# A change to a kernel

A Trainium2 kernel in Tile for eight cores. Each change is traced through the code before it is run; then its result is given, and at the end why.

## The reference

~~~python
import numpy as np
import jax
import jax.numpy as jnp
def _softmax(x, axis=-1):
    return jax.nn.softmax(x, axis=axis)
def _gelu(x):
    return jax.nn.gelu(x, approximate=True)
def _silu(x):
    return jax.nn.silu(x)
def _sigmoid(x):
    return jax.nn.sigmoid(x)
def _layernorm(x, axis=-1, eps=1e-05):
    m = jnp.mean(x, axis=axis, keepdims=True)
    v = jnp.var(x, axis=axis, keepdims=True)
    return (x - m) / jnp.sqrt(v + eps)
def _scatter_add(tgt, idx, src, axis=0):
    return tgt.at[idx].add(src)
def _segment_sum(src, seg, n):
    return jax.ops.segment_sum(src, seg, n)
kernel_name = 'mk_prb_d1_jaxref_r8_2f543c'
def setup_float32(seed: int=0):
    np.random.seed(seed)
    _w = jnp.asarray
    def _L0_attn_setup():
        import jax, jax.numpy as jnp
        import numpy as np
        B, S, HID = (2, 256, 256)
        NH, NKV, HD = (32, 4, 128)
        EPS = 1e-06
        ROPE_THETA = 1000000.0
        def _rms_norm(x, w):
            xf = x.astype(jnp.float32)
            var = jnp.mean(xf * xf, axis=-1, keepdims=True)
            return (w * (xf * jax.lax.rsqrt(var + EPS))).astype(x.dtype)
        def _rope_tables(seq_len, head_dim, dtype):
            inv_freq = 1.0 / ROPE_THETA ** (jnp.arange(0, head_dim, 2, dtype=jnp.float32) / head_dim)
            t = jnp.arange(seq_len, dtype=jnp.float32)
            freqs = jnp.outer(t, inv_freq)
            emb = jnp.concatenate([freqs, freqs], axis=-1)
            return (jnp.cos(emb).astype(dtype), jnp.sin(emb).astype(dtype))
        def _rotate_half(x):
            x1, x2 = jnp.split(x, 2, axis=-1)
            return jnp.concatenate([-x2, x1], axis=-1)
        def _apply_rope(q, k, cos, sin):
            cos = cos[None, None, :, :]
            sin = sin[None, None, :, :]
            q = q * cos + _rotate_half(q) * sin
            k = k * cos + _rotate_half(k) * sin
            return (q, k)
        key = jax.random.key(0)
        ks = jax.random.split(key, 7)
        s = 0.02
        return {'hidden_states': jax.random.normal(ks[0], (B, S, HID), jnp.float32), 'Wq': jax.random.normal(ks[1], (HID, NH * HD), jnp.float32) * s, 'Wk': jax.random.normal(ks[2], (HID, NKV * HD), jnp.float32) * s, 'Wv': jax.random.normal(ks[3], (HID, NKV * HD), jnp.float32) * s, 'Wo': jax.random.normal(ks[4], (NH * HD, HID), jnp.float32) * s, 'q_norm_w': jnp.ones((HD,), jnp.float32), 'k_norm_w': jnp.ones((HD,), jnp.float32)}
    _L0_attn_in = _L0_attn_setup()
    def _L0_ffn_setup():
        import jax, jax.numpy as jnp
        import numpy as np
        BF16 = jnp.bfloat16
        E4M3 = jnp.float8_e4m3fn
        FEATURES = 256
        HIDDEN = 1024
        B, S = (4, 256)
        def _qdot(x, w, out_dtype=BF16):
            return jnp.dot(x.astype(E4M3), w.astype(E4M3), preferred_element_type=out_dtype)
        key = jax.random.key(0)
        k1, k2, k3 = jax.random.split(key, 3)
        x = jax.random.normal(k1, (B, S, FEATURES), dtype=BF16)
        w_gating = jax.random.normal(k2, (2, FEATURES, HIDDEN), dtype=jnp.float32) / np.sqrt(FEATURES)
        w_linear = jax.random.normal(k3, (HIDDEN, FEATURES), dtype=jnp.float32) / np.sqrt(HIDDEN)
        return {'x': x, 'w_gating': w_gating, 'w_linear': w_linear}
    _L0_ffn_in = _L0_ffn_setup()
    _d = {'L0_attn_hidden_states': _L0_attn_in['hidden_states'], 'L0_attn_Wq': _L0_attn_in['Wq'], 'L0_attn_Wk': _L0_attn_in['Wk'], 'L0_attn_Wv': _L0_attn_in['Wv'], 'L0_attn_Wo': _L0_attn_in['Wo'], 'L0_attn_q_norm_w': _L0_attn_in['q_norm_w'], 'L0_attn_k_norm_w': _L0_attn_in['k_norm_w'], 'L0_ffn_w_gating': _L0_ffn_in['w_gating'], 'L0_ffn_w_linear': _L0_ffn_in['w_linear']}
    _x0 = _d['L0_attn_hidden_states']
    _d['L0_attn_hidden_states'] = jax.random.normal(jax.random.fold_in(jax.random.key(0), 1), (4, 512, 256), dtype=_x0.dtype)
    del _x0
    return _d
def reference_float32(L0_attn_hidden_states, L0_attn_Wq, L0_attn_Wk, L0_attn_Wv, L0_attn_Wo, L0_attn_q_norm_w, L0_attn_k_norm_w, L0_ffn_w_gating, L0_ffn_w_linear):
    def _L0_attn_ref(hidden_states, Wq, Wk, Wv, Wo, q_norm_w, k_norm_w):
        import jax, jax.numpy as jnp
        import numpy as np
        B, S, HID = (2, 256, 256)
        NH, NKV, HD = (32, 4, 128)
        EPS = 1e-06
        ROPE_THETA = 1000000.0
        def _rms_norm(x, w):
            xf = x.astype(jnp.float32)
            var = jnp.mean(xf * xf, axis=-1, keepdims=True)
            return (w * (xf * jax.lax.rsqrt(var + EPS))).astype(x.dtype)
        def _rope_tables(seq_len, head_dim, dtype):
            inv_freq = 1.0 / ROPE_THETA ** (jnp.arange(0, head_dim, 2, dtype=jnp.float32) / head_dim)
            t = jnp.arange(seq_len, dtype=jnp.float32)
            freqs = jnp.outer(t, inv_freq)
            emb = jnp.concatenate([freqs, freqs], axis=-1)
            return (jnp.cos(emb).astype(dtype), jnp.sin(emb).astype(dtype))
        def _rotate_half(x):
            x1, x2 = jnp.split(x, 2, axis=-1)
            return jnp.concatenate([-x2, x1], axis=-1)
        def _apply_rope(q, k, cos, sin):
            cos = cos[None, None, :, :]
            sin = sin[None, None, :, :]
            q = q * cos + _rotate_half(q) * sin
            k = k * cos + _rotate_half(k) * sin
            return (q, k)
        b, s, _ = hidden_states.shape
        scaling = HD ** (-0.5)
        q = (hidden_states @ Wq).reshape(b, s, NH, HD)
        k = (hidden_states @ Wk).reshape(b, s, NKV, HD)
        v = (hidden_states @ Wv).reshape(b, s, NKV, HD)
        q = _rms_norm(q, q_norm_w)
        k = _rms_norm(k, k_norm_w)
        q = jnp.transpose(q, (0, 2, 1, 3))
        k = jnp.transpose(k, (0, 2, 1, 3))
        v = jnp.transpose(v, (0, 2, 1, 3))
        cos, sin = _rope_tables(s, HD, q.dtype)
        q, k = _apply_rope(q, k, cos, sin)
        groups = NH // NKV
        k = jnp.repeat(k, groups, axis=1)
        v = jnp.repeat(v, groups, axis=1)
        scores = jnp.einsum('bhqd,bhkd->bhqk', q, k) * scaling
        causal = jnp.tril(jnp.ones((s, s), bool))
        scores = jnp.where(causal[None, None], scores, jnp.finfo(scores.dtype).min)
        attn = jax.nn.softmax(scores.astype(jnp.float32), axis=-1).astype(q.dtype)
        out = jnp.einsum('bhqk,bhkd->bhqd', attn, v)
        out = jnp.transpose(out, (0, 2, 1, 3)).reshape(b, s, NH * HD)
        return out @ Wo
    def _L0_ffn_ref(x, w_gating, w_linear):
        import jax, jax.numpy as jnp
        import numpy as np
        BF16 = jnp.bfloat16
        E4M3 = jnp.float8_e4m3fn
        FEATURES = 256
        HIDDEN = 1024
        B, S = (4, 256)
        def _qdot(x, w, out_dtype=BF16):
            return jnp.dot(x.astype(E4M3), w.astype(E4M3), preferred_element_type=out_dtype)
        ff_gate = _qdot(x, w_gating[0])
        gate_value = jax.nn.gelu(ff_gate)
        ff1 = _qdot(x, w_gating[1])
        activations = gate_value * ff1
        outputs = _qdot(activations, w_linear)
        return outputs
    x = L0_attn_hidden_states
    xn = _layernorm(x, axis=-1)
    x = x + _L0_attn_ref(xn, L0_attn_Wq, L0_attn_Wk, L0_attn_Wv, L0_attn_Wo, L0_attn_q_norm_w, L0_attn_k_norm_w) + _L0_ffn_ref(xn, L0_ffn_w_gating, L0_ffn_w_linear)
    return x
_drawn_inputs = setup_float32
def setup_float32(seed=0):
    import zlib
    import numpy as np
    out = dict(_drawn_inputs(seed))
    spreads = {'L0_attn_q_norm_w': (1.0, 0.6), 'L0_attn_k_norm_w': (1.0, 0.6)}
    factors = {}
    for name, (base, spread) in spreads.items():
        noise = np.random.default_rng([zlib.crc32(name.encode()), seed]).standard_normal(out[name].shape)
        drawn = base * np.exp(spread * noise) if base else spread * noise
        out[name] = jnp.asarray(drawn.astype(out[name].dtype))
    for name, factor in factors.items():
        out[name] = (out[name] * factor).astype(out[name].dtype)
    return out
def setup_inputs():
    return {k: jnp.asarray(v).astype(jnp.bfloat16) for k, v in setup_float32(0).items()}
def reference(**inputs):
    out = reference_float32(**{k: v.astype(jnp.float32) for k, v in inputs.items()})
    return jax.tree.map(lambda v: v.astype(jnp.bfloat16), out)
~~~

## The kernel

This version passes the check below. Parts that the changes do not touch are left out, as marked.

~~~python
from contextlib import ExitStack
import ml_dtypes
import numpy as np
import concourse.tile as tile
from concourse import bass, mybir
from concourse.replica_groups import CoreAddress, get_dma_mask_from_physical, logical_to_physical_core_id
BF = mybir.dt.bfloat16
F32 = mybir.dt.float32
U16 = mybir.dt.uint16
I32 = mybir.dt.int32
ALU = mybir.AluOpType
ACTF = mybir.ActivationFunctionType
ET = mybir.EngineType
P = 128
NT = 4
# ... lines 16 to 32 left out
def _rope():
    inv = (1.0 / 1000000.0 ** (np.arange(0, 128, 2, dtype=np.float32) / 128)).astype(np.float32)
    f = np.outer(np.arange(512, dtype=np.float32), inv).astype(np.float32)
    e = np.concatenate([f, f], -1).T
# ... lines 37 to 45 left out
def kernel(tc: tile.TileContext, ins: dict, outs: list) -> None:
# ... lines 47 to 49 left out
    V, S, G, T, SP = nc.vector, nc.scalar, nc.gpsimd, nc.tensor, nc.sync
    with ExitStack() as ctx:
        cctx = ExitStack()
        cst = ctx.enter_context(tc.tile_pool(name="cst", bufs=1))
        wk = ctx.enter_context(tc.tile_pool(name="wk", bufs=2))
        psQ = ctx.enter_context(tc.tile_pool(name="psQ", bufs=2, space=bass.MemoryType.PSUM))
        psB = ctx.enter_context(tc.tile_pool(name="psB", bufs=1, space=bass.MemoryType.PSUM))
        psS = ctx.enter_context(tc.tile_pool(name="psS", bufs=2, space=bass.MemoryType.PSUM))
        psO = ctx.enter_context(tc.tile_pool(name="psO", bufs=1, space=bass.MemoryType.PSUM))
        psT = ctx.enter_context(tc.tile_pool(name="psT", bufs=1, space=bass.MemoryType.PSUM))
# ... lines 60 to 63 left out
        wv_sb = c([P, 2, 256], BF, "wv_sb")
        rp = c([P, 2, 512], BF, "rp")
        wrow = c([1, 2, 256], BF, "wrow")
        warm = c([P, 512], BF, "warm")
        one = c([1, 1], BF, "one")
# ... lines 69 to 75 left out
        wf = c([P, 4], F32, "wf")
        epsc = c([P, 2], F32, "epsc")
        tabs = [c([P, 2, 512], BF, "tab0"), c([P, 2, 512], BF, "tab1")]
# ... lines 79 to 82 left out
        xT = c([P, 2, 512], BF, "xT")
        xqT = c([P, 2, 512], BF, "xqT")
        kf = c([P, 2, 512], BF, "kf")
        rk = c([P, 2, 4], F32, "rk")
        v1 = c([P, NT, 2, 130], BF, "v1")
        wgq = c([P, 4, 512], BF, "wgq")
        wgm = c([P, 4, 512], BF, "wgm")
        wlq = c([P, 1024], BF, "wlq")
        wlm = c([P, 1024], BF, "wlm")
        gl = c([P, 4, 512], BF, "gl")
        ab = c([P, 4, 512], BF, "ab")
        am = c([P, 4, 512], BF, "am")
# ... lines 95 to 104 left out
        recs = c([P, 16, 4], F32, "recs")
        mines = {qt: c([P, 256], BF, f"mine{qt}") for qt in range(NT)}
        recvs = {qt: c([P, 8, 256], BF, f"recv{qt}") for qt in range(NT)}
# ... lines 108 to 111 left out
        for qt in range(NT - 1, -1, -1):
            for u4 in range(4):
                units.append(dict(kind="q", qt=qt, u4=u4, g=u4 // 2))
        NU = len(units)
        def get(i):
            return units[i] if 0 <= i < NU else None
        def pe_proj(u):
            ps = u["ps"] = psQ.tile([P, 512], F32, name="qps", tag="qps")
            if u["kind"] == "k":
                for k in range(2):
                    T.matmul(ps[:], wk_sb[:, k, u["g"] * P : (u["g"] + 1) * P], xT[:, k, :], start=(k == 0), stop=(k == 1))
            else:
                qt = u["qt"]
                for j in range(4):
                    h = u["u4"] * 4 + j
                    for k in range(2):
                        T.matmul(ps[:, j * P : (j + 1) * P], wq_sb[:, k, h * P : (h + 1) * P], xT[:, k, qt * P : (qt + 1) * P], start=(k == 0), stop=(k == 1))
        def act_evac(u):
            u["qb"] = wk.tile([P, 512], BF, name="qb", bufs=7)
            u["sq"] = wk.tile([P, 512], BF, name="sq", bufs=4)
            u["qs"] = wk.tile([P, 512], BF, name="qs", bufs=6)
            S.copy(out=u["qb"][:], in_=u["ps"][:])
            if not u.get("pool_sq"):
                S.activation(out=u["sq"][:], in_=u["ps"][:], func=ACTF.Square)
            else:
                G.tensor_tensor(out=u["sq"][:], in0=u["qb"][:], in1=u["qb"][:], op=ALU.mult)
            if u.get("pe_swap"):
                return
            SP.dma_start(out=u["qs"][0:64, :], in_=u["qb"][64:128, :])
            SP.dma_start(out=u["qs"][64:128, :], in_=u["qb"][0:64, :])
        def tile_qb(u):
            u["qb"] = wk.tile([P, 512], BF, name="qb", bufs=7)
            return u["qb"][:]
        def tile_sq(u):
            u["sq"] = wk.tile([P, 512], BF, name="sq", bufs=4)
            return u["sq"][:]
        def tab_of(u, i):
            if u["kind"] == "k":
                return v3(tabs[1][:, i, :])
            return tabs[0][:, i, u["qt"] * P : (u["qt"] + 1) * P].unsqueeze(1).to_broadcast([P, 4, P])
        def pe_swap(u):
            u["qs"] = psS.tile([P, 512], F32, name="qsp", tag="s")
            T.matmul(u["qs"][:], swp[:], u["qb"][:], start=True, stop=True)
        def pe_ssq(u, host=None):
            if host is None:
                pool, tag = (psB, "ss") if u["kind"] == "q" else (psT, "tp")
                host = pool.tile([P, 512], F32, name="ssx", tag=tag)[:]
            u["sc"] = host[:, 300:304]
            for j in range(4):
                T.matmul(u["sc"][:, j : j + 1], u["sq"][:, j * P : (j + 1) * P], inv128[:], start=True, stop=True)
        def act_rsqrt(u):
            ln = wk.tile([P, 4], F32, name="ln")
            S.activation(out=ln[:], in_=u["sc"], func=ACTF.Ln, bias=epsc[:, 0:1])
            if u["kind"] == "k":
                dst = rk[:, u["g"], :]
            else:
                u["rq"] = wk.tile([P, 4], BF, name="rq")
                dst = u["rq"][:]
            S.activation(out=dst, in_=ln[:], func=ACTF.Exp, scale=-0.5)
        def pe_bcast(u):
            u["ss"] = psB.tile([P, 512], F32, name="ss", tag="ss")
            for j in range(4):
                T.matmul(u["ss"][:, j * P : (j + 1) * P], u["rq"][:, j : j + 1].to_broadcast([P, P]), ident[:], start=True, stop=True)
        def dve_t(u, eng=None):
            u["t"] = wk.tile([P, 512], BF, name="rt", bufs=6)
            (eng or V).tensor_tensor(out=v3(u["t"][:]), in0=v3(u["qb"][:]), in1=tab_of(u, 0), op=ALU.mult)
        def pool_u(u, eng=None):
            u["u"] = wk.tile([P, 512], BF, name="ru", bufs=4)
            (eng or G).tensor_tensor(out=v3(u["u"][:]), in0=v3(u["qs"][:]), in1=tab_of(u, 1), op=ALU.mult)
        def dve_fin(u, mid=None):
            if u["kind"] == "k":
                V.tensor_tensor(out=kf[:, u["g"], :], in0=u["t"][:], in1=u["u"][:], op=ALU.add)
                return
            V.tensor_tensor(out=u["t"][:], in0=u["t"][:], in1=u["u"][:], op=ALU.add)
            if mid:
                mid()
            u["qf"] = qfs[:, u["qt"] * 4 + u["u4"], :]
            V.tensor_tensor(out=u["qf"], in0=u["t"][:], in1=u["ss"][:], op=ALU.mult)
        def pe_s(u, kt):
            s = psS.tile([P, 512], F32, name="s", tag="s")
            u.setdefault("s", {})[kt] = s
            ks = kfn if u.get("kn") else kf
            T.matmul(s[:], ks[:, u["g"], kt * P : (kt + 1) * P], u["qf"], start=True, stop=True)
        def act_exp(u, kt):
            pt = wk.tile([P, 512], BF, name=f"pt{kt}", tag=f"pt{kt}", bufs=3)
            u.setdefault("pt", {})[kt] = pt
            sc = {} if u.get("kn") else dict(scale=rk[:, u["g"], kt : kt + 1])
            S.activation(out=pt[:], in_=u["s"][kt][:], func=ACTF.Exp, **sc)
        def pool_mask(u):
# ... lines 201 to 223 stand in the diff
                T.transpose(u["tp"][:, j, :], u["on"][:, j * P : (j + 1) * P], ident[:])
        def dve_ot(u, act=False):
            (S.copy if act else V.tensor_copy)(out=oT[:, u["u4"] * 4 : u["u4"] * 4 + 4, u["qt"] * P : (u["qt"] + 1) * P], in_=u["tp"][:])
        def y_mm(y, qt, ffn_part, heads, start, stop):
            jobs = [(act[:, m, qt * P : (qt + 1) * P], wlq[:, m * 256 : (m + 1) * 256]) for m in range(4)] if ffn_part else []
            jobs += [(oT[:, h, qt * P : (qt + 1) * P], wo_sb[:, h, :]) for h in heads]
            for i, (l, r) in enumerate(jobs):
                T.matmul(y, l, r, start=start and i == 0, stop=stop and i == len(jobs) - 1)
        def y_evac(y, qt, first=True):
            if first:
                V.scalar_tensor_tensor(out=mines[qt][:], in0=x_sb[:, qt, :], scalar=0.5, in1=y, op0=ALU.mult, op1=ALU.add)
            else:
                V.tensor_tensor(out=mines[qt][:], in0=mines[qt][:], in1=y, op=ALU.add)
        def y_out(qt, ffn_part=True, heads=range(16), first=True):
            y = psQ.tile([P, 256], F32, name="y", tag="qps")
            y_mm(y[:], qt, ffn_part, heads, True, True)
            y_evac(y[:], qt, first)
        def e4m3_m(m, src):
            V.tensor_scalar(m.bitcast(U16), src.bitcast(U16), 0x7F80, None, ALU.bitwise_and)
            V.tensor_scalar(m, m, 2.0**-6, 24.0, ALU.max, ALU.mult)
# ... lines 244 to 246 left out
        bgq, pbgq = [], []
        def quant2(pairs, pool_sub):
            for dst, src, eb, m in pairs:
                bgq.append(lambda m=m, eb=eb: V.tensor_scalar(m.bitcast(U16), eb.bitcast(U16), 0x7F80, None, ALU.bitwise_and))
            for dst, src, eb, m in pairs:
                bgq.append(lambda m=m: V.tensor_scalar(m, m, 2.0**-6, 24.0, ALU.max, ALU.mult))
            for dst, src, eb, m in pairs:
                bgq.append(lambda dst=dst, src=src, m=m: V.tensor_tensor(out=dst, in0=src, in1=m, op=ALU.add))
                if pool_sub:
                    bgq[-1].then_pool = lambda dst=dst, m=m: G.tensor_tensor(out=dst, in0=dst, in1=m, op=ALU.subtract)
            for dst, src, eb, m in pairs:
                if not pool_sub:
                    bgq.append(lambda dst=dst, src=src, m=m: V.tensor_tensor(out=dst, in0=dst, in1=m, op=ALU.subtract))
        def pop(k=1):
            for _ in range(k):
                if bgq:
                    f = bgq.pop(0)
                    f()
                    if hasattr(f, "then_pool"):
                        pbgq.append(f.then_pool)
        def xq_tr():
            tp = psT.tile([P, NT, 2, P], BF, name="tpq", tag="tp")
            for t in range(NT):
                for k in range(2):
                    T.transpose(tp[:, t, k, :], xq[:, t, k * P : (k + 1) * P], ident[:])
# ... lines 272 to 292 stand in the diff
                if rank:
                    pnc, rid, mask = _to_rank0(arm, rank)
                    cc.remote_dma(recvs[qt][:, rank, :], mines[qt][:], remote_sem=cc.sems[qt], pid=pnc, routing_id=rid, dma_engine_mask=mask)
                else:
                    total = sum(_to_rank0(arm, r)[2].bit_count() for r in range(1, 8))
                    cc.wait_entry_barrier(synchronizes=[recvs[qt][:]])
                    cc.wait_inc(cc.sems[qt], total, acquire=[recvs[qt][:]])
        def check_dens():
            V.tensor_reduce(out=ok[:, 0:1], in_=recs[:].rearrange("p u j -> p (u j)"), op=ALU.max, axis=mybir.AxisListType.X)
            V.tensor_reduce(out=ok[:, 1:2], in_=recs[:].rearrange("p u j -> p (u j)"), op=ALU.min, axis=mybir.AxisListType.X)
            V.tensor_scalar(ok[:, 2:3], ok[:, 0:1], DEN_MAX, None, ALU.is_le)
            V.scalar_tensor_tensor(out=okb[:], in0=ok[:, 1:2], scalar=1.0 / DEN_MAX, in1=ok[:, 2:3], op0=ALU.is_ge, op1=ALU.mult)
            fp = psS.tile([P, 512], F32, name="fp", tag="s")
            T.matmul(fp[0:1, 0:1], okb[:], inv128[:], start=True, stop=True)
            V.tensor_scalar(flag[:], fp[0:1, 0:1].to_broadcast([1, 16]), -128.0, 128.0, ALU.mult, ALU.add)
            cc.remote_dma_broadcast_einops(flags[:], flag[:], remote_sem=cc.sems[NT], repeat="R p f -> S p R f")
        def final(qt, rc, own=True):
            rv = rc[qt][:].rearrange("p (b two) f -> p b two f", two=2)
            fin = wk.tile([P, 4, 256], BF, name="fin")
            if own:
                V.tensor_tensor(out=fin[:, 0, :], in0=mines[qt][:], in1=rc[qt][:, 1, :], op=ALU.add)
                V.tensor_tensor(out=fin[:, 1:4, :], in0=rv[:, 1:4, 0, :], in1=rv[:, 1:4, 1, :], op=ALU.add)
            else:
                V.tensor_tensor(out=fin[:], in0=rv[:, :, 0, :], in1=rv[:, :, 1, :], op=ALU.add)
            SP.dma_start(out=out[:, qt * P : (qt + 1) * P, :].rearrange("b p f -> p b f"), in_=fin[:])
        def k_norm(g):
            rkb = wk.tile([P, 4], BF, name="rkb")
            V.tensor_copy(out=rkb[:], in_=rk[:, g, :])
            bc = psT.tile([P, 512], F32, name="bc", tag="tp")
            for j in range(4):
                T.matmul(bc[:, j * P : (j + 1) * P], rkb[:, j : j + 1].to_broadcast([P, P]), ident[:], start=True, stop=True)
            V.tensor_tensor(out=kfn[:, g, :], in0=kf[:, g, :], in1=bc[:], op=ALU.mult)
        def fallback():
            qff = qfs[:].rearrange("p u n -> p (u n)")
            with tc.For_i(0, 8) as hh:
                for qt in range(NT):
                    for g in range(2):
                        nk = (qt + 1) * P
                        s = psS.tile([P, 512], F32, name="sfb", tag="s")
                        T.matmul(s[:, 0:nk], qff[:, bass.ds(hh * P + (qt * 2048 + g * 1024), P)], kfn[:, g, 0:nk], start=True, stop=True)
                        sf = wk.tile([P, 512], F32, name="sf")
                        V.tensor_copy(out=sf[:, 0:nk], in_=s[:, 0:nk])
                        G.affine_select(out=sf[:, nk - P : nk], in_=sf[:, nk - P : nk], compare_op=ALU.is_ge, fill=-3.0e38, base=0, pattern=[[-1, P]], channel_multiplier=1)
                        nm = wk.tile([P, 2], F32, name="nm")
                        V.tensor_reduce(out=nm[:, 0:1], in_=sf[:, 0:nk], op=ALU.max, axis=mybir.AxisListType.X)
                        V.tensor_scalar(nm[:, 1:2], nm[:, 0:1], -1.0, None, ALU.mult)
                        p = wk.tile([P, 512], BF, name="pfb")
                        S.activation(out=p[:, 0:nk], in_=sf[:, 0:nk], func=ACTF.Exp, bias=nm[:, 1:2])
                        tp = psT.tile([P, 4, P], BF, name="tfb", tag="tp")
                        for kt in range(qt + 1):
# ... lines 343 to 355 stand in the diff
            with tc.For_i(0, NT) as qi:
                y = psT.tile([P, 256], F32, name="yfb", tag="tp")
                for m in range(4):
                    T.matmul(y[:], act[:, m, bass.ds(qi * P, P)], wlq[:, m * 256 : (m + 1) * 256], start=(m == 0), stop=False)
                for h in range(16):
                    T.matmul(y[:], oT[:, h, bass.ds(qi * P, P)], wo_sb[:, h, :], start=False, stop=(h == 15))
                V.scalar_tensor_tensor(out=mine_all[:, bass.ds(qi, 1), :], in0=x_sb[:, bass.ds(qi, 1), :], scalar=0.5, in1=y[:].unsqueeze(1), op0=ALU.mult, op1=ALU.add)
            with tc.collective(replica_groups=GROUP, shared_outs=[recvs[q][:] for q in range(NT)], sems=NT) as cf:
                for qt in range(NT):
                    cf.remote_dma_broadcast_einops(recvs[qt][:], mine_all[:, qt, :], remote_sem=cf.sems[qt], repeat="R p f -> S p R f")
                for qt in range(NT):
                    cf.wait_inc(cf.sems[qt], 16, acquire=[recvs[qt][:]])
            for qt in range(NT):
                final(qt, recvs, own=False)
        with tc.manual_schedule(engines={ET.PE, ET.Activation, ET.DVE, ET.Pool, ET.SP}):
            xv = hid[0].rearrange("(t p) f -> p t f", p=P)
            wqv = ins["L0_attn_Wq"][:, :].rearrange("(c p) n -> p c n", p=P)
            SP.dma_start(out=x_sb[:, 0:2, :], in_=xv[:, 0:2, :])
            for i, nm in ((1, "L0_attn_k_norm_w"), (0, "L0_attn_q_norm_w")):
                w = ins[nm][:].rearrange("(o r d) -> o r d", o=1, r=1).to_broadcast([1, 2, P])
                S.dma_start(out=wrow[:, i, :].rearrange("o (r d) -> o r d", r=2), in_=w)
            SP.dma_start(out=x_sb[:, 2:4, :], in_=xv[:, 2:4, :])
            S.preload_act_table_set("natural_log_exp_and_others")
            SP.dma_start(out=wk_sb[:], in_=ins["L0_attn_Wk"][:, :].rearrange("(c p) n -> p c n", p=P))
            SP.dma_start(out=rp[:], in_=rope[:, :, :])
            for u4 in range(4):
                SP.dma_start(out=wq_sb[:, :, u4 * 512 : (u4 + 1) * 512], in_=wqv[:, :, u4 * 512 : (u4 + 1) * 512])
                if u4 == 0:
                    SP.dma_start(out=wv_sb[:], in_=ins["L0_attn_Wv"][:, :].rearrange("(c p) n -> p c n", p=P))
                if u4 == 1:
                    SP.dma_start(out=wg_sb[:], in_=ins["L0_ffn_w_gating"][:, :, :].rearrange("g (c p) n -> p (g c) n", p=P))
            V.memset(epsc[:, 0:1], EPS_RMS)
            V.memset(epsc[:, 1:2], EPS_LN)
            V.memset(one[:], 1.0)
            V.memset(warm[:], 0.0)
            G.memset(ident[:], 0.0)
            G.affine_select(out=ident[:], in_=ident[:], compare_op=ALU.not_equal, fill=1.0, base=0, pattern=[[-1, P]], channel_multiplier=1)
            G.memset(inv128[:], 1.0 / 128.0)
            G.memset(v1[:, :, :, 128:130], 1.0)
            for qt in range(2):
                G.memset(recvs[qt][:].rearrange("p r f -> p (r f)").bitcast(F32), 0.0)
            G.dma_start(out=wl_sb[:], in_=ins["L0_ffn_w_linear"][:, :].rearrange("(c p) n -> p c n", p=P))
            G.dma_start(out=wo_sb[:], in_=ins["L0_attn_Wo"][:, :].rearrange("(h p) n -> p h n", p=P))
# ... lines 399 to 407 stand in the diff
            sts = [wk.tile([P, 6], F32, name="st", bufs=4) for t in range(NT)]
            for t in range(NT):
                V.bn_stats(out=sts[t][:], in_=x_sb[:, t, :])
            for t in range(NT):
# ... lines 412 to 437 stand in the diff
            tabq(slice(384, 512))
            K0, K1, Q0, Q1, Q2 = units[:5]
            K0["pe_swap"] = Q0["pe_swap"] = True
            K1["pool_sq"] = True
            for u in units[5:9]:
                u["pool_sq"] = True
            for u in units[5:]:
                u["kn"] = True
            pe_proj(K0)
            pe_proj(Q0)
            S.copy(out=tile_qb(K0), in_=K0["ps"][:])
# ... lines 449 to 484 stand in the diff
            def xn_f32(t):
                G.tensor_scalar(xn32[:, t, :], x_sb[:, t, :], mv[:, t, 0:1], rs[:, t : t + 1], ALU.subtract, ALU.mult)
            xbg = lambda: [quant2([(xq[:, t, :], xn32[:, t, :], xnb[:, t, :], xm[:, t, :]) for t in (i, i + 1)], False) for i in (0, 2)]
            for i in (0, 2):
                quant2([(wgq[:, t, :], wg_sb[:, t, :], wg_sb[:, t, :], wgm[:, t, :]) for t in (i, i + 1)], True)
# ... lines 490 to 504 stand in the diff
                u = get(n + 2) if n < NQ else None
                uAs = [get(i) for i in ([n + 5] if n < 4 else [9, 10] if n == 4 else [n + 6]) if i < NU]
                uR = get(n + 4) if n + 4 < NU else None
                uB = get(n + 3) if n + 3 < NU else None
                uD = get(n + 1) if n + 1 >= 2 and n + 1 < NU else None
                uE = get(n) if n >= 2 and n < NU else None
                q = quota.get(n, 0)
                if n == 12:
# ... lines 513 to 552 stand in the diff
                for kt in kts[3:]:
# ... lines 554 to 588 stand in the diff
            check_dens()
            y_mm(yl[:, 0:256], 0, False, range(12, 16), False, True)
            y_evac(yl[:, 0:256], 0)
            send(0)
            for qt in (1, 0):
                final(qt, recvs)
            cc.wait_inc(cc.sems[NT], 16, acquire=[flags[:]])
            V.tensor_reduce(out=flagi[:], in_=flags[:].rearrange("o r f -> o (r f)"), op=ALU.max, axis=mybir.AxisListType.X)
        cctx.close()
        bad = nc.values_load(flagi[0:1, 0:1], min_val=0, max_val=P)
        with tc.If(bad > 0):
            fallback()
~~~

## The check

Each version is built for the chip and then run in the instruction-level simulator with its race detector on. The run must end, and the outputs must be finite and agree with the reference within bounds. A version can fail by a data race, a semaphore race, a deadlock, NaN or inf, wrong values, a read of memory that it has not written, or a refusal by the build. The simulator fills memory that was never written with NaN and refuses most reads of bytes that still belong to an earlier tile. Tile gives a tile its slot at its first write; tiles of one tag take their slots in the order in which the code first writes them, while other ready work may be reordered; a deadlock over slots is found when the kernel is built. The race detector takes semaphore waits and drains, with what follows from them, as order. Queue order serves between TensorE's matmuls and transposes, except in the row-tile case below; on another engine it does not order a compute instruction's write after an earlier compute instruction's read, whatever the distance. It also counts as data races, when nothing orders them, two engines on one PSUM bank and 32-partition quadrant, reads included; two matmuls from different row tiles of one tiling mode into one bank and quadrant; and two Pool instructions in which different Q7 cores both read or both write the same 16 partitions, the cores being counted from each operand's start partition. A wait on an engine's compute instruction covers its earlier compute instructions. Most reads of SBUF or PSUM bytes last written under another tensor's name are refused, padding included.

## Change 1, to the kernel above

~~~diff
--- before.py
+++ after.py
@@ -201,23 +201,24 @@
             pt = u["pt"][u["qt"]]
             G.affine_select(out=pt[:], in_=pt[:], compare_op=ALU.is_ge, fill=0.0, base=0, pattern=[[0, 4], [1, P]], channel_multiplier=-1)
         def pe_pv(u, b):
-            if b == 0:
-                u["o"] = psO.tile([P, 2, 512], F32, name="o", tag="o")
+            o = psO.tile([P, 512], F32, name=f"o{b}", tag=f"o{b}")
+            u.setdefault("o", {})[b] = o
             qt = u["qt"]
             kts = kt_order(qt)[1:] + [qt]
             for j in (2 * b, 2 * b + 1):
                 for i, kt in enumerate(kts):
-                    T.matmul(u["o"][:, b, (j % 2) * 129 : (j % 2) * 129 + 129], u["pt"][kt][:, j * P : (j + 1) * P], v1[:, kt, u["g"], 0:129], start=(i == 0), stop=(i == qt))
+                    T.matmul(o[:, (j % 2) * 129 : (j % 2) * 129 + 129], u["pt"][kt][:, j * P : (j + 1) * P], v1[:, kt, u["g"], 0:129], start=(i == 0), stop=(i == qt))
         def kt_order(qt):
             return [qt] + list(range(qt))
-        def dve_norm(u, mid=None):
-            ov = u["o"][:, :, 0:258].rearrange("p b (j e) -> p b j e", j=2)
-            rec = recs[:, u["qt"] * 4 + u["u4"], :].rearrange("p (b j o) -> p b j o", b=2, o=1)
-            V.reciprocal(out=rec, in_=ov[:, :, :, 128:129])
+        def dve_norm(u, b, mid=None):
+            ov = u["o"][b][:, 0:258].rearrange("p (j e) -> p j e", j=2)
+            rec = recs[:, u["qt"] * 4 + u["u4"], 2 * b : 2 * b + 2].unsqueeze(2)
+            V.reciprocal(out=rec, in_=ov[:, :, 128:129])
             if mid:
                 mid()
-            u["on"] = wk.tile([P, 512], BF, name="on", bufs=3)
-            V.tensor_tensor(out=u["on"][:].rearrange("p (b j d) -> p b j d", b=2, j=2), in0=ov[:, :, :, 0:128], in1=rec.to_broadcast([P, 2, 2, 128]), op=ALU.mult)
+            if b == 0:
+                u["on"] = wk.tile([P, 512], BF, name="on", bufs=3)
+            V.tensor_tensor(out=u["on"][:, b * 256 : b * 256 + 256].rearrange("p (j d) -> p j d", j=2), in0=ov[:, :, 0:128], in1=rec.to_broadcast([P, 2, 128]), op=ALU.mult)
         def pe_tr(u):
             u["tp"] = psT.tile([P, 4, P], BF, name="tpo", tag="tp")
             for j in range(4):
@@ -272,21 +273,20 @@
             V.tensor_copy(out=xqT[:].rearrange("p k (t q) -> p t k q", t=NT), in_=tp[:])
         def ffn():
             S.preload_act_table_set("gelu_apprx_tanh_and_others")
-            go = psO.tile([P, 2, 512], F32, name="go", tag="o")
-            for mp in range(2):
-                for mm in range(2):
-                    m = mp * 2 + mm
-                    gp = psS.tile([P, 512], F32, name="gp", tag="s")[:] if mp == 0 else go[:, mm, :]
-                    for k in range(2):
-                        T.matmul(gp, wgq[:, k, m * P : (m + 1) * P], xqT[:, k, :], start=(k == 0), stop=(k == 1))
-                    S.activation(out=gl[:, m, :], in_=gp, func=ACTF.Gelu_apprx_tanh)
-                for mm in range(2):
-                    m = mp * 2 + mm
-                    up = psQ.tile([P, 512], F32, name="up", tag="qps")
-                    for k in range(2):
-                        T.matmul(up[:], wgq[:, 2 + k, m * P : (m + 1) * P], xqT[:, k, :], start=(k == 0), stop=(k == 1))
-                    V.tensor_tensor(out=ab[:, m, :], in0=gl[:, m, :], in1=up[:], op=ALU.mult)
+            for m in range(4):
+                pool, tag = ((psS, "s"), (psS, "s"), (psO, "o0"), (psO, "o1"))[m]
+                gp = pool.tile([P, 512], F32, name="gp", tag=tag)
+                for k in range(2):
+                    T.matmul(gp[:], wgq[:, k, m * P : (m + 1) * P], xqT[:, k, :], start=(k == 0), stop=(k == 1))
+                S.activation(out=gl[:, m, :], in_=gp[:], func=ACTF.Gelu_apprx_tanh)
             S.preload_act_table_set("natural_log_exp_and_others")
+            for m in range(4):
+                up = psQ.tile([P, 512], F32, name="up", tag="qps")
+                for k in range(2):
+                    T.matmul(up[:], wgq[:, 2 + k, m * P : (m + 1) * P], xqT[:, k, :], start=(k == 0), stop=(k == 1))
+                V.tensor_tensor(out=ab[:, m, :], in0=gl[:, m, :], in1=up[:], op=ALU.mult)
+                if m == 1:
+                    pop(len(bgq))
         def send(qt):
             for arm in tc.SwitchCoreId([ET.Pool], n=NARM):
                 rank = arm.logical % 8
@@ -343,13 +343,13 @@
                             T.transpose(tp[:, kt, :], p[:, kt * P : (kt + 1) * P], ident[:])
                         pt = wk.tile([P, 4, P], BF, name="ptf")
                         V.tensor_copy(out=pt[:, 0 : qt + 1, :], in_=tp[:, 0 : qt + 1, :])
-                        o = psO.tile([P, 2, 512], F32, name="ofb", tag="o")
+                        o = psO.tile([P, 512], F32, name="ofb", tag="o0")
                         for kt in range(qt + 1):
-                            T.matmul(o[:, 0, 0:129], pt[:, kt, :], v1[:, kt, g, 0:129], start=(kt == 0), stop=(kt == qt))
+                            T.matmul(o[:, 0:129], pt[:, kt, :], v1[:, kt, g, 0:129], start=(kt == 0), stop=(kt == qt))
                         rec = wk.tile([P, 1], F32, name="recf")
-                        V.reciprocal(out=rec[:], in_=o[:, 0, 128:129])
+                        V.reciprocal(out=rec[:], in_=o[:, 128:129])
                         on = wk.tile([P, P], BF, name="onf")
-                        V.tensor_scalar(on[:], o[:, 0, 0:128], rec[:], None, ALU.mult)
+                        V.tensor_scalar(on[:], o[:, 0:128], rec[:], None, ALU.mult)
                         to = psT.tile([P, P], BF, name="tof", tag="tp")
                         T.transpose(to[:], on[:], ident[:])
                         V.tensor_copy(out=oT[:, bass.ds(hh + g * 8, 1), qt * P : (qt + 1) * P], in_=to[:].unsqueeze(1))
@@ -399,9 +399,9 @@
             V.tensor_copy(out=swp[:, 0:64], in_=ident[:, 64:128])
             V.tensor_copy(out=swp[:, 64:128], in_=ident[:, 0:64])
             def warm_up(k):
-                wps = psO.tile([P, 2, 512], F32, name="wup", tag="o")
+                wps = [psO.tile([P, 512], F32, name="wup", tag=f"o{i}") for i in range(2)]
                 for i in range(k):
-                    T.matmul(wps[:, i % 2, :], warm[:, 0:P], warm[:], start=True, stop=True)
+                    T.matmul(wps[i % 2][:], warm[:, 0:P], warm[:], start=True, stop=True)
             mv = c([P, NT, 2], F32, "mv")
             rs = c([P, NT], F32, "rs")
             rl = c([P, NT], F32, "rl")
@@ -412,26 +412,27 @@
                 V.bn_aggr(out=mv[:, t, :], in_=sts[t][:])
             S.activation(out=rl[:], in_=mv[:, :, 1], func=ACTF.Ln, bias=epsc[:, 1:2])
             S.activation(out=rs[:], in_=rl[:], func=ACTF.Exp, scale=-0.5)
-            warm_up(12)
-            wps = psT.tile([P, 512], F32, name="wps", tag="tp")
-            for i in (1, 0):
+            warm_up(7)
+            for i, (pool, tag) in ((1, (psT, "tp")), (0, (psB, "ss"))):
+                wps = pool.tile([P, 512], F32, name="wps", tag=tag)
                 for j in range(2):
-                    T.matmul(wps[:, 2 * i + j : 2 * i + j + 1], wrow[:, i, 64 * j : 64 * j + P], one[:], start=True, stop=True)
+                    T.matmul(wps[:, j : j + 1], wrow[:, i, 64 * j : 64 * j + P], one[:], start=True, stop=True)
+                if i:
+                    V.tensor_scalar(wf[:, 2:4], wps[:, 0:2], 128.0**-0.5, None, ALU.mult)
+                    warm_up(2)
+            for j in range(2):
+                S.activation(out=tabs[1][:, j, :], in_=rp[:, j, :], func=ACTF.Copy, scale=wf[:, 2 + j : 3 + j])
             for t in range(NT):
                 V.tensor_scalar(xnb[:, t, :], x_sb[:, t, :], mv[:, t, 0:1], rs[:, t : t + 1], ALU.subtract, ALU.mult)
-                if t == 1:
-                    V.tensor_scalar(wf[:, 2:4], wps[:, 2:4], 128.0**-0.5, None, ALU.mult)
-                    V.tensor_copy(out=wf[:, 0:2], in_=wps[:, 0:2])
-            for t, (pool, tag) in enumerate(((psT, "tp"), (psS, "s"), (psS, "s"), (psB, "ss"))):
+            V.tensor_copy(out=wf[:, 0:2], in_=wps[:, 0:2])
+            for t, (pool, tag) in enumerate(((psT, "tp"), (psS, "s"), (psS, "s"), (psQ, "qps"))):
                 tp = pool.tile([P, 2, P], BF, name="tpx", tag=tag)
                 for k in range(2):
                     T.transpose(tp[:, k, :], xnb[:, t, k * P : (k + 1) * P], ident[:])
-                if t % 2:
+                if t != 2:
                     V.tensor_copy(out=xT[:, :, t * P : (t + 1) * P], in_=tp[:])
                 else:
                     S.copy(out=xT[:, :, t * P : (t + 1) * P], in_=tp[:])
-            for j in range(2):
-                S.activation(out=tabs[1][:, j, :], in_=rp[:, j, :], func=ACTF.Copy, scale=wf[:, 2 + j : 3 + j])
             def tabq(cs):
                 for j in range(2):
                     G.tensor_scalar(tabs[0][:, j, cs], rp[:, j, cs], wf[:, j : j + 1], None, ALU.mult)
@@ -449,36 +450,33 @@
             S.copy(out=tile_qb(Q0), in_=Q0["ps"][:])
             S.activation(out=tile_sq(Q0), in_=Q0["ps"][:], func=ACTF.Square)
             pe_swap(K0)
-            dve_t(K0, G)
+            dve_t(K0)
             pool_u(K0, V)
             pe_swap(Q0)
+            dve_t(Q0, G)
+            pool_u(Q0, V)
             pe_ssq(Q0)
             act_rsqrt(Q0)
             S.activation(out=tile_sq(K0), in_=K0["ps"][:], func=ACTF.Square)
             pe_proj(Q1)
-            dve_t(Q0)
             dve_fin(K0)
-            pool_u(Q0, V)
             pe_bcast(Q0)
             dve_fin(Q0)
             pe_ssq(K0)
             act_rsqrt(K0)
             act_evac(Q1)
-            tabq(slice(0, 384))
-            vp = psO.tile([P, 2, 512], F32, name="vp", tag="o")
+            tabq(slice(256, 384))
+            vp = [psO.tile([P, 512], F32, name="vp", tag=f"o{i}") for i in range(2)]
             for kt in range(4):
                 for k in range(2):
-                    T.matmul(vp[:, kt // 2, (kt % 2) * 256 : (kt % 2) * 256 + 256], xT[:, k, kt * P : (kt + 1) * P], wv_sb[:, k, :], start=(k == 0), stop=(k == 1))
-            pe_proj(K1)
-            pe_ssq(Q1)
-            pe_proj(Q2)
-            act_evac(K1)
-            act_evac(Q2)
+                    T.matmul(vp[kt // 2][:, (kt % 2) * 256 : (kt % 2) * 256 + 256], xT[:, k, kt * P : (kt + 1) * P], wv_sb[:, k, :], start=(k == 0), stop=(k == 1))
             dve_t(Q1)
             for half in range(2):
-                V.tensor_copy(out=v1[:, half * 2 : half * 2 + 2, :, 0:128], in_=vp[:, half, :].rearrange("p (t g d) -> p t g d", t=2, g=2))
-            dve_t(K1)
-            dve_t(Q2)
+                V.tensor_copy(out=v1[:, half * 2 : half * 2 + 2, :, 0:128], in_=vp[half][:].rearrange("p (t g d) -> p t g d", t=2, g=2))
+            def early(u):
+                pe_proj(u)
+                act_evac(u)
+                dve_t(u)
             def k1_rest():
                 pool_u(K1, V)
                 dve_fin(K1)
@@ -490,15 +488,15 @@
             xbg()
             wlf = wl_sb[:].rearrange("p a n -> p (a n)")
             halves = [slice(0, 512), slice(512, 1024)]
-            XQ_AT, FFN_AT = 8, 8
+            XQ_AT, FFN_AT = 7, 8
             y_at = {
-                6: [lambda: y_out(3, ffn_part=False)],
+                7: [lambda: y_out(3, ffn_part=False)],
                 10: [lambda: y_out(2, ffn_part=False)],
-                13: [lambda: y_out(3, heads=(), first=False)],
-                14: [lambda: y_out(2, heads=(), first=False), lambda: y_out(1)],
+                13: [lambda: y_out(3, heads=(), first=False), lambda: y_out(2, heads=(), first=False)],
+                14: [lambda: y_out(1)],
             }
             send_at = {14: [3, 2], 16: [1]}
-            quota = {1: 3, 2: 4, 3: 4, 4: 4, 5: 4, 6: 5, 7: 5, 8: 4, 9: 6, 10: 6, 11: 6, 12: 6}
+            quota = {1: 3, 2: 4, 3: 4, 4: 4, 5: 4, 6: 5, 7: 4, 9: 5, 10: 5, 11: 4, 12: 4}
             NQ = NU - 2
             cc = None
             for n in range(NQ + 2):
@@ -513,40 +511,45 @@
                     cc = cctx.enter_context(tc.collective(replica_groups=GROUP, shared_outs=[r[:] for r in (*recvs.values(), flags)], sems=NT + 1))
                 if n == 0:
                     pool_u(uB)
-                if uB and n == 0:
-                    act_rsqrt(uB)
+                    pe_ssq(uB)
                 kts = kt_order(u["qt"]) if u else []
                 for kt in kts[:2]:
                     pe_s(u, kt)
                     act_exp(u, kt)
                     if kt == u["qt"]:
                         pool_mask(u)
+                if n == 0:
+                    act_rsqrt(uB)
+                    early(K1)
+                    early(Q2)
                 if uR:
                     pool_u(uR)
+                for f in y_at.get(n, []):
+                    f()
+                if n in (2, 5):
+                    tabq(slice(128, 256) if n == 2 else slice(0, 128))
                 if n < 4:
                     xn_f32(n)
                 while pbgq:
                     pbgq.pop(0)()
                 if 9 <= n < 11:
                     G.memset(recvs[n - 7][:].rearrange("p r f -> p (r f)").bitcast(F32), 0.0)
-                for uA in uAs:
+                for uA in uAs if n else []:
                     pe_proj(uA)
                     act_evac(uA)
-                if n == 0:
-                    pe_ssq(K1)
-                    act_rsqrt(K1)
                 if uB:
                     pe_bcast(uB)
                     dve_fin(uB, pop if q > 0 else None)
                     if q > 1:
                         pop()
-                for uA in uAs:
+                for uA in uAs if n else []:
                     dve_t(uA)
                 for kt in kts[2:3]:
                     pe_s(u, kt)
                     act_exp(u, kt)
                 if uD:
                     pe_pv(uD, 0)
+                    dve_norm(uD, 0, pop if q > 2 else None)
                 if uE:
                     pe_tr(uE)
                     dve_ot(uE, n >= 9)
@@ -554,35 +557,30 @@
                     pe_s(u, kt)
                     act_exp(u, kt)
                 if n == 0:
+                    early(uAs[0])
+                    pe_ssq(K1)
+                    act_rsqrt(K1)
                     k1_rest()
                 if n in (1, 2):
                     k_norm(n - 1)
                 if uD:
                     pe_pv(uD, 1)
+                if uD:
+                    dve_norm(uD, 1)
                 if uR:
-                    pe_ssq(uR, uD["o"][:, 0, :] if uD else None)
+                    pe_ssq(uR, uD["o"][0] if uD else None)
                     act_rsqrt(uR)
-                if uD:
-                    dve_norm(uD, pop if q > 2 else None)
                 pop(max(0, q - 3))
                 if n == XQ_AT:
-                    xq_tr()
-                if n == FFN_AT:
                     pop(len(bgq))
                     while pbgq:
                         pbgq.pop(0)()
+                    xq_tr()
+                if n == FFN_AT:
+                    quant2([(wlq[:, h], wlf[:, h], wlf[:, h], wlm[:, h]) for h in halves], False)
                     ffn()
-                    quant2([(act[:, m, :], ab[:, m, :], ab[:, m, :], am[:, m, :]) for m in range(2)], False)
-                    quant2([(act[:, m, :], ab[:, m, :], ab[:, m, :], am[:, m, :]) for m in range(2, 4)], False)
-                    quant2([(wlq[:, h], wlf[:, h], wlf[:, h], wlm[:, h]) for h in halves], False)
-                for f in y_at.get(n, []):
-                    f()
-                if n == 17:
-                    final(3, recvs)
-                    final(2, recvs)
-                if n in send_at:
-                    for qt in send_at[n]:
-                        send(qt)
+                    quant2([(act[:, m, :], ab[:, m, :], ab[:, m, :], am[:, m, :]) for m in range(2)], True)
+                    quant2([(act[:, m, :], ab[:, m, :], ab[:, m, :], am[:, m, :]) for m in range(2, 4)], True)
                 if n == NQ:
                     yl = psQ.tile([P, 512], F32, name="yl", tag="qps")
                     y_mm(yl[:, 0:256], 0, True, range(12), True, False)
~~~

### Trace

1. The diff in order, without judgement.
 - `pe_pv`, `dve_norm`: the two-bank PSUM tile `o` becomes one-bank tiles with tags `o0`, `o1`; normalisation runs per half.
 - `ffn`: four gates go to `s`, `s`, `o0`, `o1`; then four `up` tiles, with a `pop(len(bgq))` at m == 1.
 - `fallback`: `ofb` becomes one bank of `o0`.
 - `warm_up`: two tiles; 7 matmuls, then 2 more.
 - Prologue: `wps` on `tp` and `ss`; `tabs[1]` is filled earlier; the fourth `tpx` goes on `qps`.
 - Pre-loop: K1 and Q2 work moves into `early(u)`; `vp` becomes two tiles; `tabq` is cut into pieces.
 - Constants: `XQ_AT`, `y_at`, `quota`.
 - Loop head: `y_at` calls, `tabq` and `early` are placed.
 - Loop tail: `pe_ssq` host becomes `uD["o"][0]`; FFN quantisation is reordered; the trailing block with `y_at`, `final(3, recvs)`, `final(2, recvs)` and `send(qt)` is removed.

2. PSUM `psO` had one slot of two banks; it now has two tags of one bank each, so the bank total is unchanged. In trip n, `pe_pv(uD, 0)` writes o0, `dve_norm(uD, 0)` reads it, `pe_ssq(uR, uD["o"][0])` writes columns 300:304, and `act_rsqrt` reads those. Columns 0:258 were consumed before. Does the `start=True` of `pe_ssq` damage a live group? The Trainium skill (PSUM) states that `first_mm` clears the bits and not the data over the bank; both o0 groups are already finished, so nothing is lost. Next trip's o0 waits for `act_rsqrt`, which lies earlier on every engine's list. Closed.

3. Shapes in `dve_norm`: `ov` is [128, 2, 129], `ov[:, :, 128:129]` is [128, 2, 1], and `rec` is `recs[:, i, 2b:2b+2].unsqueeze(2)`, also [128, 2, 1]. The output view of `on` is [128, 2, 128]. `on` is created at b == 0 and both halves are written before `pe_tr` one trip later. Each VectorE instruction has one PSUM input. Closed.

4. `wps`: does the late `V.tensor_copy(out=wf[:, 0:2], in_=wps[:, 0:2])` read the right tile? The loop ends with i = 0, so `wps` is the `ss` tile, holding q weights in columns 0:2. The i = 1 tile on `tp` is read by `tensor_scalar` before the first `tpx` takes `tp`. `pe_ssq(Q0)` takes `ss` next, after the V copy. `tabs[1]` reads `wf[:, 2:4]`, written above it. Closed.

5. Start-up slots: the `qps` tag with two slots receives tpx, K0, Q0, Q1, K1, Q2, Q3. Each is evacuated by ACT or V before a PE write two tiles later would need its slot. `sq` with four slots receives Q0, K0, Q1, K1, Q2, Q3; `pe_ssq(Q0)` and `pe_ssq(K0)` precede Q2 and Q3. The `ss` order is wps, ssx(Q0), ss(Q0), ssx(Q1), ss(Q1), ssx(Q2), each consumed before the next. No cycle appears.

6. `tabs[0]` columns: 384:512 before Q0; 256:384 before the loop, and unit 6 (qt 2) first uses it in trip 1. 128:256 is written at n = 2, and unit 10 (qt 1) is first met at n = 4. 0:128 is written at n = 5, and unit 14 is met at n = 8. All written before use.

7. FFN operands. At n = 7 `bgq` and `pbgq` are emptied before `xq_tr`. At n = 8 the `wlq` work is 8 items, popped inside `ffn` at m == 1. The activations add 12 items. The quota pops 5 at n = 9, 5 at n = 10 and 4 at n = 11, so all 12 have run by n = 11. Pool subtractions are drained by the `while pbgq` of n = 12. `y_out(3, heads=(), first=False)` at n = 13 comes after. Closed. Attention heads: qt 3 is units 2..5, transposed by n = 5, used at n = 7; qt 2 is units 6..9, used at n = 10; qt 1 is units 10..13, used at n = 14. Closed.

8. Removed block: where do sends for 3, 2 and 1 now stand? `send_at = {14: [3, 2], 16: [1]}` remains a dictionary. Its only printed reader was
 `if n in send_at:` / `for qt in send_at[n]:` / `send(qt)`, all with a minus. Of the removed block, the loop-head hunk adds back only
 `for f in y_at.get(n, []):` / `f()`. The last hunk's header says 35 old lines and 30 new ones; the printed lines count to 35 and 30. The middle header says 45 new lines and 45 are printed. The hunks with old lines 505 to 512 and 553 cover the whole loop, so no moved copy is hidden there. After the loop stands only `send(0)`.

9. Same question for output: `final(3, recvs)` and `final(2, recvs)` are also minus lines with no plus. After the loop stands `for qt in (1, 0): final(qt, recvs)`. `final(qt)` is the writer of `out[:, qt*P:(qt+1)*P, :]`, so on the main path rows 0..255 are written and rows 256..511 are not.

10. Could `fallback()` fill them? It calls `final(qt, recvs, own=False)` for every qt, but only under `tc.If(bad > 0)`. `flag` is 128 − 128·mean(okb), which is zero when every denominator reciprocal lies inside the bounds. `DEN_MAX` is in left-out lines; its purpose is the exceptional case, and the norms hold scores to modest sizes, so the branch should be skipped.

11. What results on rank 0: for qt = 1, `final(1)` adds `mines[1]` to `recvs[1]` slots that hold the prologue `G.memset` zeros, since no remote DMA carries qt 1. Those rows are finite and lack seven cores' parts. For qt 2 and 3 nothing reaches `out`, so the output bytes keep the never-written fill, which is NaN.

12. Does a wait hang first? The waits for sems 3, 2 and 1 sat inside `send`, so they left together with the increments. `send(0)` keeps its increment, barrier and wait; `cc.sems[NT]` keeps the broadcast and `wait_inc(..., 16)`. No orphan wait is left.

13. Weighing: slots, banks and early reads hold. The missing `final(3)`, `final(2)` and three sends are certain on every schedule. Half the output rows are forecast to hold NaN, with the qt 1 rows finite but wrong beside them. A zero-filled output buffer would make it wrong values instead.

Verdict before the run: it produces NaN or inf (chance of passing: 3 in 100).

### Result

The version gave wrong values.

~~~text
AssertionError: relative error 8.402427e-01 > 2e-2
assert 0.8402426734077227 < 0.02
~~~

## Trying a fix

Steps 8 and 9 found it. The error 0.8402 fits it, with unwritten rows 256 to 511 counting as zeros and rows 128 to 255 holding only rank 0's part. The trip tail must again call `final(3, recvs)`, `final(2, recvs)` and the `send_at` sends.

~~~diff
--- before.py
+++ after.py
@@ -582,4 +582,10 @@
                     quant2([(act[:, m, :], ab[:, m, :], ab[:, m, :], am[:, m, :]) for m in range(2)], True)
                     quant2([(act[:, m, :], ab[:, m, :], ab[:, m, :], am[:, m, :]) for m in range(2, 4)], True)
+                if n == 17:
+                    final(3, recvs)
+                    final(2, recvs)
+                if n in send_at:
+                    for qt in send_at[n]:
+                        send(qt)
                 if n == NQ:
                     yl = psQ.tile([P, 512], F32, name="yl", tag="qps")
~~~

The sends of trip 14 follow the `y_out` calls of trip 13, and trip 16 follows `y_out(1)` of trip 14, so each `mines` tile is complete. The collective opens at trip 12, after the `recvs` memsets. `NQ + 2` is 18, so trip 17 exists and every row block gets its writer. The added risk is the restored receives meeting the new slot order; the sends and finals use no PSUM, so it is small. Chance of passing: 92 in 100.

The patched version passed the check.

The pass confirms that the restored stores and sends were what was missing. It does not show what the output held before, and the patched version was not run on a chip. The patch cures the fault, adds no order beyond the deleted lines and keeps the rest of the change. The sends could also stand at the loop head after the `y_at` calls; no run tested that.

## Why change 1 failed

The rule comes from the code: `final(qt, ...)` is the sole writer of its row block of `out`, and on the main path `send` alone pushes `mines[qt]`. Before the change, the block at the tail of each trip kept both for blocks 3 and 2 and the send for block 1. A chip would also give a wrong output, since the missing sends and stores are absent from the program itself.

The trace in hindsight. Steps 8 to 10 reached the cause. Step 11 went wrong: "the output bytes keep the never-written fill, which is NaN." It carried the fill rule over to the kernel's output tensor without support. The message gives a finite relative error, so the compared output held no NaN, and the unwritten rows were finite, likely zero.

The printed code could not settle what the output starts with. It did settle a fault that holds either way: the `G.memset` zeros leave block 1 finite and wrong. Step 13 named the zero-filled alternative and ranked it second, although only the unproved fill separated the two.

The counts in steps 6 and 7 hold: 8 `wlq` items popped inside `ffn`, 12 activation items against pops of 5, 5 and 4, and the units' first trips 1, 4 and 8. The doubt in step 10 is also answered: had `fallback()` run, it would have stored all four blocks. The patched version passed with only the deleted `final` and `send` lines back, so the check found no second fault behind the first.

To carry over. When a change moves a block within a loop, look for each deleted call (`send`, `final`) among the added lines, and for a remaining reader of each table such as `send_at`. Do not forecast NaN from output rows left unstored unless the initial content of the output tensor is known.
